# A change to a kernel

A Trainium2 kernel in raw Bass. Each change is traced through the code before it is run; then its result is given, and at the end why.

## The inputs

From the reference program:

~~~python
kernel_name = 'mk_hybrid_d1_jaxref_r8_8e816c'
~~~

The reference program's inputs, by name, type and shape:

~~~text
L0_attn_a_x: float32 [16, 256, 128]
L0_attn_a_Wq: float32 [128, 128]
L0_attn_a_bq: float32 [128]
L0_attn_a_Wk: float32 [128, 128]
L0_attn_a_bk: float32 [128]
L0_attn_a_Wv: float32 [128, 128]
L0_attn_a_bv: float32 [128]
L0_attn_a_Wo: float32 [128, 128]
L0_attn_a_bo: float32 [128]
L0_attn_a_W1: float32 [128, 512]
L0_attn_a_b1: float32 [512]
L0_attn_a_W2: float32 [512, 128]
L0_attn_a_b2: float32 [128]
L0_attn_a_g1: float32 [128]
L0_attn_a_beta1: float32 [128]
L0_attn_a_g2: float32 [128]
L0_attn_a_beta2: float32 [128]
L0_attn_b_Wq: float32 [128, 1024]
L0_attn_b_bq: float32 [1024]
L0_attn_b_Wk: float32 [128, 1024]
L0_attn_b_bk: float32 [1024]
L0_attn_b_Wv: float32 [128, 1024]
L0_attn_b_bv: float32 [1024]
L0_attn_b_Wo: float32 [1024, 128]
L0_attn_b_bo: float32 [128]
L0_ffn_Wqkv: float32 [384, 128]
L0_ffn_bqkv: float32 [384]
L0_ffn_Wo: float32 [128, 128]
L0_ffn_bo: float32 [128]
L0_ffn_g1: float32 [128]
L0_ffn_be1: float32 [128]
L0_ffn_g2: float32 [128]
L0_ffn_be2: float32 [128]
L0_ffn_Wg: float32 [8, 128]
L0_ffn_W1: float32 [8, 128, 512]
L0_ffn_b1: float32 [8, 512]
L0_ffn_W2: float32 [8, 512, 128]
L0_ffn_b2: float32 [8, 128]
~~~

## The kernel

This version passes the check below. Parts that the changes do not touch are left out, as marked.

~~~python
from contextlib import ExitStack
import numpy as np
import concourse.bass as bass
from concourse import mybir
F32 = mybir.dt.float32
I32 = mybir.dt.int32
U32 = mybir.dt.uint32
ALU = mybir.AluOpType
ACT = mybir.ActivationFunctionType
AX = mybir.AxisListType
P = 128
D = 128
S, B = 16, 256
T = S * B
NT = T // P
PAIRS = NT // 2
HA = 16
HM, DM = 4, 32
HB, DB = 16, 64
F = 512
FC = F // P
E = 8
ET = (T + E * (P - 1)) // P
EW = F + F + D
# ... lines 25 to 27 left out
PAY = 2 * D + 1
HAT = 0.125
ROW = 1.0 / (D * HAT)
EPS = 1e-5
NOWHERE = 1 << 20
GUARD_RUN = 4
PAYS = 5
# ... lines 35 to 47 left out
def after(eng, sem, count):
    if not (isinstance(count, int) and count <= 0):
        eng.wait_ge(sem, count)
def build(nc, A, out):
    ctx = ExitStack()
    with ctx:
        def sb(name, shape, dt=F32):
            return ctx.enter_context(nc.sbuf_tensor(name, shape, dt))
        def sem(name):
            return ctx.enter_context(nc.semaphore(name))
        bank = [ctx.enter_context(nc.psum_tensor(f"bank{b}", [P, 512], F32)) for b in range(4)]
        wide = ctx.enter_context(nc.psum_tensor("wide", [P, 2048], F32))
        bank += [wide[:, 512 * b:512 * (b + 1)] for b in range(4)]
        x1_dram = nc.dram_tensor("x1_dram", [T, D], F32)
        x2_dram = nc.dram_tensor("x2_dram", [T, D], F32)
# ... lines 63 to 73 left out
        minus4, eps4 = sb("minus4", [P, 4]), sb("eps4", [P, 4])
        mvs, nmean, var_m = sb("mvs", [P, 3, 4, 2]), sb("nmean", [P, 3, 4]), sb("var_m", [P, 3, 4])
# ... lines 76 to 101 left out
        g2f, b2f = sb("g2f", [P, D]), sb("b2f", [P, D])
# ... lines 103 to 108 left out
        we = sb("we", [P, E, EW])
# ... lines 110 to 113 left out
        xa = sb("xa", [P, NT, D])
# ... lines 115 to 118 left out
        rstd = sb("rstd", [P, 3, 6])
        shift = sb("shift", [P, 3, 4])
# ... lines 121 to 159 left out
        rows_e = sb("rows_e", [P, E * F])
        hid_f = sb("hid_f", [P, 2048])
        def parts(whole, *shapes):
# ... lines 163 to 172 left out
            assert at <= whole.shape[1], at
            return cut
        HALF = 3 * HB * DB
        wa_raw, wa1_raw, wf_raw, wf_t, wfo_raw, row_a2, fold_a = parts(
            early[:, HALF:], (3 * D,), (F,), (3, D), (3 * D,), (D,), (D + F + D,), (P,))
# ... lines 178 to 184 stand in the diff
        hid, = parts(hid_f, (2, FC, 2 * P))
        k_x, p_t = parts(early, (3, HM, 2 * P), (3, 4, 2 * HM, 32))
        _, q_s, p_c, s16, v_m = parts(late, (2 * P,), (3, 2 * P), (3, 2 * P), (3, 2 * HM, 16), (6, 2, P))
        zt_m, zg_t = zt[:, :, :, :].rearrange("p c n t -> p (c n) t"), z0[:, :, :, :].rearrange("p c n t -> p c (n t)")
        we_t, passed, rows_m, rows_c, ends_m = parts(late, (3, EW), (ET, 1 + E), (ET, E), (ET, E), (E, E))
        pay, = parts(rows_e, (PAYS, 2, PAY))
        zs, = parts(rows_e, (ZS, PAY))
        hid_e, = parts(hid_f, (3, FC, P))
# ... lines 193 to 199 left out
        def on(engine):
            def add(f):
                programs[engine].append(f)
                return f
            return add
        @on("gpsimd")
        def _(pool):
# ... lines 207 to 212 left out
            nc.gpsimd.memset(minus4[:, :], -1.0)
            nc.gpsimd.memset(eps4[:, :], EPS)
# ... lines 215 to 220 left out
            def select(out_, in_, pattern, base, mult, op, fill):
                return nc.gpsimd.affine_select(out=out_, in_=in_, compare_op=op, fill=fill, base=base,
                                               pattern=pattern, channel_multiplier=mult)
            select(ident[:, :], zero[:, 0:P], [[-1, P]], 0, 1, ALU.not_equal, 1.0).then_inc(const_step, 1)
            pool.wait_ge(const_step, 6)
            nc.gpsimd.tensor_scalar(centre[:, :], ident[:, :], 1.0, -1.0 / D, ALU.mult, ALU.add).then_inc(eyes_made, 1)
# ... lines 227 to 232 left out
            nc.gpsimd.tensor_scalar(rooms_up[:, :], rooms[:, :], 1.0, (1.0 - P) / 2, ALU.mult, ALU.add).then_inc(const_step, 1)
# ... lines 234 to 251 left out
        w_o_in = sem("w_o_in")
# ... lines 253 to 263 left out
        loads_a = [(row_a2[:, 0:D], row(a["bo"])), (row_a2[:, D:D + F], row(a["b1"])), (row_a2[:, D + F:], row(a["b2"])),
                   (wa_o[:, :], a["Wo"]), (wa1_raw[:, :], a["W1"]),
                   (wa2[:, :, :], a["W2"].rearrange("(c p) d -> p c d", p=P)),
# ... lines 267 to 275 stand in the diff
        loads_o += [(we[:, e, F:2 * F].rearrange("p (c d) -> p c d", c=FC),
                     f["W2"][e].rearrange("(c p) d -> p c d", p=P)) for e in range(E)]
        loads_o += [(bias_b[8 * m:8 * m + 8, :], b[v].rearrange("(c p) -> c p", p=P))
                    for m, v in enumerate(("bq", "bk", "bv"))]
        loads_o += [(bo[:, :], row(b["bo"]).to_broadcast([P, D])),
                    (wb_o[:, :, :], b["Wo"].rearrange("(c p) d -> p c d", p=P))]
        @on("sync")
        def _(sp):
            xs = a["x"].rearrange("s (h p) d -> p (s h) d", p=P)
            for n, (lo, hi) in enumerate(X_PARTS):
                sp.dma_start(xa[:, lo:hi, :], xs[:, lo:hi, :]).then_inc(x_back[n], 16)
# ... lines 287 to 290 left out
            for dst, src in loads_o:
                sp.dma_start(dst, src).then_inc(w_o_in, 16)
# ... lines 293 to 300 left out
        hat_kept = sem("hat_kept")
# ... lines 302 to 309 left out
        def folds(dve):
# ... lines 311 to 314 left out
            nc.vector.tensor_scalar(fold_a[:, :], centre[:, :], col[:, 0:1], col16[:, 1:2], ALU.mult, ALU.add)
            nc.vector.tensor_scalar(fold_f[:, :], centre[:, :], col[:, 2:3], col16[:, 3:4], ALU.mult,
                                    ALU.add).then_inc(folds_made, 1)
            nc.vector.tensor_reduce(out=pmask[:, :], in_=blk16.rearrange("p (q two c) -> p two q c", q=4, two=2)[:, :, :, 0],
                                    axis=AX.X, op=ALU.add).then_inc(fold_step, 1)
            nc.vector.memset(v_r[:, :, :, P:P + 1], 1.0).then_inc(ones_col, 1)
            nc.vector.tensor_reduce(out=b_low[:, :], in_=reached[:, :], axis=AX.X, op=ALU.add).then_inc(fold_step, 1)
# ... lines 322 to 324 left out
            nc.vector.tensor_scalar(token[:, :], token_f[:, :], b_low[:, 0:1], None, ALU.add).then_inc(tokens_made, 1)
        HAT_BANK, HAT_BANK_B = (4, 5), (6, 7)
        def hat(width, lhsT, rhs, bias, dst, **kw):
            return dict(width=width, parts=[(0, width, [(lhsT, rhs)] + ([(spread[:, :], bias)] if bias is not None else []))],
                        dst=dst, **kw)
        hats_a = [hat(3 * D, centre[:, :], wa_raw[:, :], row_a[:, :], wa_qkv[:, :]),
                  hat(D, centre[:, :], ident[:, :], row_a2[:, 0:D], ra0[:, :]),
                  hat(F, fold_a[:, :], wa1_raw[:, :], row_a2[:, D:D + F], wa1[:, :]),
                  hat(D, fold_a[:, :], ident[:, :], row_a2[:, D + F:], ra1[:, :])]
        N_A = len(hats_a)
        turned = [dict(width=3 * D, turns=[(n * D, wf_raw[:, n, :], ident[:, :]) for n in range(3)], dst=wf_t[:, :]),
                  dict(width=D, turns=[(0, wfo_raw[:, :], ident[:, :])], dst=wf_o[:, :]),
                  dict(width=E, turns=[(0, wg_raw[:, :], ident[0:E, 0:E])], dst=wg_t[:, :])]
# ... lines 338 to 345 stand in the diff
                           dst=cols_b[:, :, :].rearrange("p m c -> p (m c)")))
        hats_b = [dict(width=4 * P, dst=wb_t[:, m, c:c + 4, :], cols=cols_b[:, m, c:c + 4],
                        parts=[(n * P, P, [(wb_raw[:, m, (c + n) * P:(c + n + 1) * P], centre[:, :])])
                               for n in range(4)]) for m in range(3) for c in (0, 4)]
        N_T = N_A + len(hats_f) + len(hats_b)
# ... lines 351 to 353 left out
        for h0 in (0, 1, 8, 9):
            lo = DB * (h0 % 2)
            hats_b.append(dict(width=4 * P, dst=vo[:, h0:h0 + 7:2, :], scale=DB ** -0.5,
                               parts=[(n * P, P, [(wb_t[lo:lo + DB, 2, h0 // 2 + n, :], wb_o[lo:lo + DB, h0 // 2 + n, :])])
                                      for n in range(4)]))
# ... lines 359 to 364 stand in the diff
                to = hat_bank(n)
                after(pe, hat_kept, max(n - 1, job.get("after", 0)))
# ... lines 367 to 372 left out
        def with_bias(job):
            return "rows" in job or "cols" in job
        def hat_copies(eng, jobs, first, of_vector=False):
            for n, job in enumerate(jobs, first):
                if with_bias(job) != of_vector:
                    continue
                eng.wait_ge(hat_done, n + 1)
                after(eng, hat_kept, n)
                src = hat_bank(n)[:, 0:job["width"]]
                dst = job["dst"]
                def shaped(x):
                    return x.rearrange("p (n d) -> p n d", n=dst.shape[1]) if len(dst.shape) == 3 else x
                if "rows" in job:
                    copy = nc.vector.scalar_tensor_tensor(out=dst, in0=shaped(job["rows"]), scalar=ROW, in1=shaped(src),
                                                          op0=ALU.mult, op1=ALU.add)
                elif "cols" in job:
                    copy = nc.vector.tensor_tensor(dst, shaped(src), job["cols"].unsqueeze(2).to_broadcast([P, 4, P]),
                                                   ALU.add)
                else:
                    copy = nc.scalar.activation(dst, shaped(src), ACT.Copy, scale=job.get("scale", 1.0))
                copy.then_inc(hat_kept, 1)
# ... lines 394 to 400 left out
        def _(act):
            hat_copies(act, hats_a[:1], 0)
        def later_hats(body_no):
            return slice(body_no, body_no + 1) if isinstance(body_no, int) and 1 <= body_no < N_A else slice(0, 0)
        def tile(x, n):
            return x[:, bass.ds(n, 1), :].rearrange("p a d -> p (a d)")
        def both(x, n):
            return x[:, bass.ds(n * 2, 2), :]
# ... lines 409 to 412 left out
        def roots(pool, slot, body_no, lo, hi, made, step, rstd_made):
# ... lines 414 to 418 left out
            nc.gpsimd.tensor_tensor(spread_m[:, slot, 0, w], st[:, w, 2], st[:, w, 5], ALU.add).then_inc(step, 1)
            pool.wait_ge(step, body_no * 4 + 1)
            nc.gpsimd.tensor_tensor(mean[:, slot, :, w], both_m[:, slot, :, w], minus_half[:, :, w], ALU.mult)
            nc.gpsimd.tensor_scalar(spread_m[:, slot, 1, w], spread_m[:, slot, 0, w], 1.0 / D, EPS, ALU.mult,
                                    ALU.add).then_inc(step, 1)
            pool.wait_ge(step, body_no * 4 + 2)
            nc.gpsimd.tensor_tensor(spread_m[:, slot, 0, w], mean[:, slot, 1, w], mean[:, slot, 1, w],
                                    ALU.mult).then_inc(step, 1)
            pool.wait_ge(step, body_no * 4 + 3)
            nc.gpsimd.tensor_tensor(spread_m[:, slot, 0, w], spread_m[:, slot, 0, w], spread_m[:, slot, 1, w],
                                    ALU.add).then_inc(step, 1)
            pool.wait_ge(step, body_no * 4 + 4)
# ... lines 431 to 435 left out
        a_s = {n: sem("a_" + n) for n in (
# ... lines 437 to 453 left out
        def _(pe):
            g = a_s
            pe.wait_ge(hat_kept, 1)
            def body(i, s, has, lap):
# ... lines 458 to 460 left out
                if isinstance(i, int) and 3 <= i <= 5:
                    pe.wait_ge(hat_kept, min(i - 1, N_A) if i < 4 else N_A)
# ... lines 463 to 519 left out
                if has(5):
# ... lines 521 to 529 left out
                    last.then_inc(g["w2"], 1)
# ... lines 531 to 537 left out
        def _(act):
            g = a_s
            def body(i, s, has, lap):
# ... lines 541 to 547 left out
                if has(1):
                    act.wait_ge(g["kv_rows"], i)
                    rows = KV[:, :].rearrange("p (t n) -> p t n", t=2)
                    nc.scalar.activation(exp_k[:, l, :, :], rows[:, :, 0:P], ACT.Exp, bias=minus1[:, 0:1])
                    nc.scalar.activation(v_r[:, l, :, 0:P], rows[:, :, P:2 * P], ACT.Copy).then_inc(g["v"], 1)
# ... lines 553 to 569 left out
        def _(dve):
            g = a_s
            def body(i, s, has, lap):
                c, l = s % 2, (s - 1) % 2
                if has(6):
                    w2 = w2_bank(i - 6)
                    dve.wait_ge(g["w2"], i - 5)
# ... lines 577 to 586 left out
                if has(2):
                    dve.wait_ge(g["sums"], i - 1)
                    nc.vector.tensor_tensor(kv[:, c, 0, :], QM[:, 256:256 + P], blk8[:, :], ALU.mult)
                    nc.vector.tensor_scalar(kv[:, c, 1, :], blk8[:, :], QM[:, 256 + P:256 + P + 1], None,
                                            ALU.mult).then_inc(g["masked"], 1)
# ... lines 592 to 595 left out
                if has(0) or has(6):
                    dve.wait_ge(g["rstd"], i + 1)
# ... lines 598 to 607 left out
                if has(6):
# ... lines 609 to 611 left out
                    for t in range(2):
                        last = nc.vector.scalar_tensor_tensor(out=xout[:, c, t, :], in0=tmp[:, c, t, :],
                                                              scalar=rstd[:, c, 2 + t:3 + t], in1=xres[:, c, t, :],
                                                              op0=ALU.mult, op1=ALU.add)
                    last.then_inc(g["x1"], 1)
                if has(1):
                    dve.wait_ge(g["v"], i)
                    rows = KV[:, :].rearrange("p (t n) -> p t n", t=2)
                    nc.vector.scalar_tensor_tensor(out=k_r[:, l, :, :], in0=exp_k[:, l, :, :], scalar=1.0,
                                                   in1=rows[:, :, 0:P], op0=ALU.min, op1=ALU.max)
# ... lines 622 to 624 left out
                if has(2):
# ... lines 626 to 628 left out
                    nc.vector.tensor_tensor(att_t[:, c, :], ND[:, 0:256], den[:, c, :], ALU.mult).then_inc(g["att_t"], 1)
# ... lines 630 to 634 left out
                if isinstance(i, int) and i == 0:
                    folds(dve)
            dve.wait_ge(stats_init, 1)
            pipeline(dve, PAIRS, A_DEPTH, 2, body, A_FIRST)
        @on("gpsimd")
        def _(pool):
            g = a_s
            def body(i, s, has, lap):
                c = s % 2
                if has(0) or has(6):
                    made = [(g["stats2"], i - 5)] * has(6) + [(g["stats0"], i + 1)] * has(0)
                    roots(pool, c, i, 0, 4, made, g["step"], g["rstd"])
                if has(3):
                    roots(pool, c, i - 3, 4, 6, [(g["stats1"], i - 2)], g["step1"], g["rstd1"])
                if has(5):
                    if isinstance(i, int) and i == 5:
                        pool.wait_ge(w_a_in, 16 * len(loads_a))
                    after(pool, g["x1"], i - 6)
                    nc.gpsimd.tensor_tensor(xres[:, (s - 5) % 2, :, :], both(xa, i - 5), b2a[:, :].unsqueeze(1).to_broadcast([P, 2, D]),
                                            ALU.add).then_inc(g["xres"], 1)
            pipeline(pool, PAIRS, A_DEPTH, 2, body, A_FIRST)
        @on("sync")
        def _(sp):
            g = a_s
            rows = x1_dram[:, :].rearrange("(h p s) d -> p h s d", p=P, s=S)
            def body(i, s, has, lap):
                if has(6):
                    sp.wait_ge(g["x1"], i - 5)
                    sp.dma_start(rows[:, :, bass.ds(i - 6, 1), :].rearrange("p h a d -> p h (a d)"),
# ... lines 664 to 671 stand in the diff
            pe.wait_ge(a_s["tmp"], PAIRS - 1)
            pe.wait_ge(a_s["z1"], PAIRS)
# ... lines 674 to 686 stand in the diff
        m_s = {k: sem("m_" + k) for k in (
            "stats0", "stats1", "agg0", "agg1", "step", "rstd", "shift", "z0", "z1", "turned0", "turned1", "zt0", "zt1",
            "qv", "kk", "q", "k", "kd", "v", "s", "own", "max", "centred", "exp", "sum", "prob", "p_c", "att", "att_t", "wo",
            "wo_kept", "gate", "gate_read", "best", "seen", "gone0", "hot", "rank", "placed", "pos", "pay_x")}
        p_in = [sem(f"m_p_in{k}") for k in range(3)]
        sorted_ = [sem(f"m_sorted{k}") for k in range(PAYS)]
        wb_in = sem("wb_in")
# ... lines 694 to 699 stand in the diff
        def clear_k(pool, sem_, count):
# ... lines 701 to 707 stand in the diff
            @on("sync")
            def _(sp):
                g = m_s
                for sem_, count in stored_before:
                    sp.wait_ge(sem_, count)
                rows = src_dram[:, :].rearrange("(t p) d -> p t d", p=P)
                for k, (lo, hi) in enumerate(G_PARTS):
                    sp.dma_start(xa[:, lo:hi, :], rows[:, lo:hi, :]).then_inc(x_back[k], 16)
# ... lines 716 to 725 left out
                pipeline(sp, PAIRS, 1, 1, body, PAIRS)
            @on("tensor")
            def _(pe):
                g = m_s
                def body(i, s, has, lap):
# ... lines 731 to 790 left out
                    if has(6):
                        p = i - 6
                        pe.wait_ge(g["z1"], o + p + 1)
                        pe.wait_ge(g["zt0"], o + min(i + 1, PAIRS))
                        after(pe, g["zt1"], o + p)
                        for t in range(2):
                            last = nc.tensor.transpose(TT[:, 256 + t * P:256 + (t + 1) * P], pay[:, p % PAYS, t, 0:D], ident[:, :])
                        last.then_inc(g["turned1"], 1)
                    if has(4):
# ... lines 800 to 803 left out
                        for t in range(2):
                            for h in range(HM):
                                last = nc.tensor.matmul(AV[DM * h:DM * (h + 1), t * P:(t + 1) * P],
# ... lines 807 to 815 stand in the diff
                pipeline(pe, PAIRS, 9, 1, body, PAIRS)
                pe.wait_ge(g["placed"], o + PAIRS)
                nc.tensor.matmul(RB[:, 0:E], ones[:, :], gone[:, LAST, 1, :], start=True, stop=False)
                nc.tensor.matmul(RB[:, 0:E], ones[:, :], hot[:, LAST, 1, :], start=False, stop=True).then_inc(totals, 1)
            @on("scalar")
            def _(act):
                g = m_s
                def body(i, s, has, lap):
# ... lines 824 to 842 left out
                    if has(7):
                        p = i - 7
                        c, c3 = p % PAYS, p % 3
                        act.wait_ge(g["shift"], ob + p + 10)
                        if p >= PAYS:
                            act.wait_ge(sorted_[c], uses(p, PAYS, 32) - 32)
                        for t in range(2):
                            last = nc.scalar.activation(pay[:, c, t, 0:D], tmp[:, c3, t, :], ACT.Identity,
                                                        bias=shift[:, c3, 2 + t:3 + t], scale=rstd[:, c3, 2 + t:3 + t])
# ... lines 852 to 862 left out
                    if has(0):
                        act.wait_ge(g["shift"], ob + i + 1)
                        after(act, g["turned0"], o + i - 2)
                        for t in range(2):
                            last = nc.scalar.activation(z1[:, i % 3, t, :], tile(xa, i * 2 + t), ACT.Identity,
                                                        bias=shift[:, i % 3, t:t + 1], scale=rstd[:, i % 3, t:t + 1])
# ... lines 869 to 874 left out
                    if has(1):
# ... lines 876 to 881 left out
                            rows_h = slice(DM * h, DM * (h + 1))
                            last = nc.scalar.activation(k_x[rows_h, c, h, :], KB[rows_h, 0:256], ACT.Copy)
# ... lines 884 to 889 stand in the diff
                def body(i, s, has, lap):
                    scores = SB[:, 0:2 * HM * 32].rearrange("p (g two k) -> p g two k", two=2, k=16)
                    logits = GB[:, 0:2 * E].rearrange("p (t e) -> p t e", t=2)
                    weight = rank_w[:, :].unsqueeze(1).to_broadcast([P, 2, E])
                    if has(13):
                        p = i - 13
                        dve.wait_ge(g["best"], 2 * (o + p) + 2)
                        nc.vector.tensor_tensor(hot[:, p % 3, :, :], weight, best[:, :].unsqueeze(2).to_broadcast([P, 2, E]),
                                                ALU.is_equal).then_inc(g["gone0"], 1)
                    if has(8):
                        c = (i - 8) % 3
                        dve.wait_ge(g["sum"], 3 * (o + i - 8) + 2)
                        nc.vector.tensor_tensor(inv2[:, c, :, :], inv[:, c, :].unsqueeze(2).to_broadcast([P, 2 * HM, 2]),
                                                pmask[:, :].unsqueeze(1).to_broadcast([P, 2 * HM, 2]),
                                                ALU.mult).then_inc(g["sum"], 1)
                    if has(13):
                        p, c = i - 13, (i - 13) % 3
                        dve.wait_ge(g["gone0"], o + p + 1)
                        nc.vector.tensor_tensor(gone[:, c, 1, :], gone[:, c, 0, :], hot[:, c, 0, :],
                                                ALU.add).then_inc(g["hot"], 1)
# ... lines 910 to 917 left out
                    if has(8):
                        p, c = i - 8, (i - 8) % 3
                        dve.wait_ge(g["sum"], 3 * (o + p) + 3)
                        nc.vector.tensor_tensor(p_x[:, c, :, :, :],
                                                s16[:, c, :, :].unsqueeze(2).to_broadcast([P, 2 * HM, 2, 16]),
                                                inv2[:, c, :, :].unsqueeze(3).to_broadcast([P, 2 * HM, 2, 16]),
                                                ALU.mult).then_inc(g["prob"], 1)
                    if has(7):
                        p, c = i - 7, (i - 7) % 3
                        dve.wait_ge(g["own"], 2 * (o + p) + 1)
                        nc.vector.scalar_tensor_tensor(out=s16[:, c, :, :], in0=scores[:, :, 1, :], scalar=pmask[:, 1:2],
                                                       in1=s16[:, c, :, :], op0=ALU.mult, op1=ALU.add).then_inc(g["own"], 1)
# ... lines 930 to 939 stand in the diff
                        nc.vector.tensor_reduce(out=mx[:, c, :], in_=s16[:, c, :, :], axis=AX.X, op=ALU.max).then_inc(g["max"], 1)
                        dve.wait_ge(g["max"], o + p + 1)
                        nc.vector.tensor_tensor(s16[:, c, :, :], s16[:, c, :, :], mx[:, c, :].unsqueeze(2).to_broadcast([P, 2 * HM, 16]),
# ... lines 943 to 948 left out
                    if has(6):
# ... lines 950 to 954 left out
                        nc.vector.tensor_tensor(k_x[2 * DM:, c, 2:4, :], KB[2 * DM:, 0:256].unsqueeze(1).to_broadcast([2 * DM, 2, 256]),
                                                k_mask[2 * DM:, :].unsqueeze(2).to_broadcast([2 * DM, 2, 256]),
                                                ALU.mult).then_inc(g["kd"], 1)
                    if has(13):
                        p = i - 13
                        dve.wait_ge(g["rank"], o + p + 1)
                        nc.vector.tensor_tensor(place[:, :, :], RB[:, 0:2 * E].rearrange("p (t e) -> p t e", t=2),
                                                hot[:, p % 3, :, :], ALU.mult).then_inc(g["placed"], 1)
                    if has(12):
                        p = i - 12
                        after(dve, g["hot"], o + p)
                        nc.vector.tensor_tensor(gone[:, p % 3, 0, :], gone[:, (p - 1) % 3, 1, :], hot[:, (p - 1) % 3, 1, :], ALU.add)
                    if has(13):
                        p = i - 13
                        dve.wait_ge(g["placed"], o + p + 1)
                        if p >= 3:
                            dve.wait_ge(sorted_[(p - 3) % PAYS], uses(p - 3, PAYS, 32))
# ... lines 972 to 976 left out
                    if has(7):
                        p, c = i - 7, (i - 7) % 3
                        dve.wait_ge(g["exp"], o + p + 1)
                        nc.vector.tensor_reduce(out=sums[:, c, :], in_=s16[:, c, :, :], axis=AX.X, op=ALU.add).then_inc(g["sum"], 1)
                    if has(12):
                        p = i - 12
                        dve.wait_ge(g["best"], 2 * (o + p) + 1)
                        nc.vector.tensor_tensor(seen[:, :, :], logits, best[:, :].unsqueeze(2).to_broadcast([P, 2, E]),
                                                ALU.is_ge).then_inc(g["gate_read"], 1)
                        dve.wait_ge(g["gate_read"], o + p + 1)
                        nc.vector.tensor_tensor(seen[:, :, :], seen[:, :, :], weight, ALU.mult).then_inc(g["seen"], 1)
# ... lines 988 to 994 stand in the diff
                    if has(12):
                        p = i - 12
                        dve.wait_ge(g["seen"], o + p + 1)
                        nc.vector.tensor_reduce(out=best[:, :], in_=seen[:, :, :], axis=AX.X, op=ALU.max).then_inc(g["best"], 1)
                    if has(11):
# ... lines 1000 to 1005 stand in the diff
                        nc.vector.reciprocal(inv[:, c, :], sums[:, c, :]).then_inc(g["sum"], 1)
                    if has(0):
                        for k, (lo, _) in enumerate(G_PARTS):
                            if 2 * i == lo:
                                dve.wait_ge(x_back[k], 16 * (2 * n + 2))
# ... lines 1011 to 1016 stand in the diff
                if n > 0:
                    dve.wait_ge(totals, n)
# ... lines 1019 to 1023 left out
                pipeline(dve, PAIRS, 14, 1, body, PAIRS)
            @on("gpsimd")
            def _(pool):
                g = m_s
                def body(i, s, has, lap):
# ... lines 1029 to 1048 stand in the diff
                        nc.gpsimd.tensor_tensor(pay[:, p % PAYS, :, D:2 * D], both(xa, p),
                                                b2f[:, :].unsqueeze(1).to_broadcast([P, 2, D]), ALU.add).then_inc(g["pay_x"], 1)
                    if has(11):
                        p = i - 11
                        for made in ("z1", "pay_x", "pos"):
                            pool.wait_ge(g[made], o + p + 1)
                        for t in range(2):
                            nc.gpsimd.indirect_dma_start(
                                sorted_dram[n][:, :], bass.IndirectOffsetOnAxis(ap=pos[:, p % 3, t:t + 1], axis=0),
                                pay[:, p % PAYS, t, :], None).then_inc(sorted_[p % PAYS], 16)
                pipeline(pool, PAIRS, 12, 1, body, PAIRS)
        r_step, tabled = (sem("r_" + k) for k in ("step", "tabled"))
        R_STEPS = 19
        ROUND = 3.0 * 2 ** 29
        assert P == 128
        REPEAT = 16
        assert ET - NT < REPEAT <= NT
        def table(n):
            @on("vector")
            def _(dve):
# ... lines 1069 to 1073 left out
                def over_j(x):
                    return x.unsqueeze(1).to_broadcast([P, ET, E])
                dve.wait_ge(totals, n + 1)
                link(nc.vector.tensor_copy(room_end[:, :], bank[7][:, 0:E]))
# ... lines 1078 to 1082 left out
                link(nc.vector.tensor_tensor(ends_m[:, :, :], upto[:, :, :], n_tiles[:, :].unsqueeze(1).to_broadcast([P, E, E]),
                                             ALU.mult))
                link(nc.vector.tensor_reduce(out=ends[:, :], in_=ends_m[:, :, :], axis=AX.X, op=ALU.add))
                nc.vector.tensor_tensor(tile_off[:, :], rooms[:, :], n_tiles[:, :], ALU.add)
                link(nc.vector.tensor_scalar(beyond[:, :], tile_no[:, :], ends[:, E - 1:E], float(-REPEAT * P), ALU.is_ge,
                                             ALU.mult))
                link(nc.vector.tensor_tensor(tile_off[:, :], tile_off[:, :], ends[:, :], ALU.subtract))
                link(nc.vector.tensor_tensor(tile_of[:, :], tile_no[:, :], beyond[:, :], ALU.add))
                over_e = tile_of[:, :].unsqueeze(2).to_broadcast([P, ET, E])
                link(nc.vector.tensor_tensor(rows_m[:, :, :], over_e, over_j(tile_off[:, :]), ALU.add))
                link(nc.vector.tensor_tensor(passed[:, :, 1:], over_e, over_j(ends[:, :]), ALU.is_ge))
                link(nc.vector.tensor_tensor(rows_c[:, :, :], rows_m[:, :, :], over_j(room_last[:, :]), ALU.min))
                link(nc.vector.tensor_tensor(rows_c[:, :, :], rows_c[:, :, :], passed[:, :, 0:E], ALU.mult))
# ... lines 1096 to 1112 left out
        def experts(n, target):
# ... lines 1114 to 1118 left out
            def _(pool):
                g = e_s
                def body(i, s, has, lap):
# ... lines 1122 to 1124 left out
                    if has(3):
                        pool.wait_ge(g["var"], o + i - 2)
                        nc.gpsimd.tensor_tensor(rstd[:, s % 3, 0:1], var_e[:, s % 3, :], half_neg[:, 0:1],
                                                ALU.pow).then_inc(g["rstd"], 1)
# ... lines 1129 to 1135 left out
            def _(sp):
                g = e_s
                sp.wait_ge(tabled, n * 2 + 1)
                for k in range(PAYS):
                    sp.wait_ge(sorted_[k], 32 * (n + 1) * len(range(k, PAIRS, PAYS)))
# ... lines 1141 to 1148 left out
            def _(pe):
                g = e_s
                def body(i, s, has, lap):
# ... lines 1152 to 1170 left out
                    if has(2):
                        pe.wait_ge(g["relu_a"], o + i - 1)
                        pe.wait_ge(g["relu_b"], o + i - 1)
                        pe.wait_ge(g["w2"], o + i - 1)
                        after(pe, g["tmp"], o + i - 4)
                        for m in range(FC):
                            nc.tensor.matmul(VB[c2][:, 0:P], hid_e[:, c2, m, :], we_t[:, c2, F + m * P:F + (m + 1) * P],
                                             start=(m == 0), stop=False)
                        nc.tensor.matmul(VB[c2][:, 0:P], zt[:, c2, 0, 0:P], we_t[:, c2, 2 * F:], start=False,
# ... lines 1180 to 1182 left out
            def _(act):
                g = e_s
                def body(i, s, has, lap):
# ... lines 1186 to 1193 left out
                    if has(0):
                        after(act, g["hid_b"], o + i - 2)
                        e = act.value_load(owner[0:1, bass.ds(i, 1)], min_val=0, max_val=E - 1)
# ... lines 1197 to 1202 stand in the diff
                g = e_s
                def body(i, s, has, lap):
                    c, c1 = s % 3, (s - 1) % 3
# ... lines 1206 to 1217 left out
                    if has(4):
                        dve.wait_ge(g["rstd"], o + i - 3)
                        nc.vector.scalar_tensor_tensor(out=tmp[:, c1, 0, :], in0=VB[c1][:, 0:P], scalar=mv[:, c1, 0:1],
                                                       in1=g2f[:, :], op0=ALU.subtract, op1=ALU.mult).then_inc(g["tmp"], 1)
                    if has(3):
                        dve.wait_ge(g["agg"], o + i - 2)
                        nc.vector.tensor_scalar_add(var_e[:, c, :], mv[:, c, 1:2], EPS).then_inc(g["var"], 1)
                    if has(4):
# ... lines 1226 to 1229 left out
                        nc.vector.tensor_tensor(dest[:, c1, :], row[:, 2 * D:].bitcast(U32), drop[:, bass.ds(i, 1)], ALU.add).then_inc(g["dest"], 1)
                        nc.vector.scalar_tensor_tensor(out=xout[:, c1, 0, :], in0=tmp[:, c1, 0, :],
                                                       scalar=rstd[:, c1, 0:1], in1=row[:, D:2 * D], op0=ALU.mult,
                                                       op1=ALU.add).then_inc(g["y"], 1)
                    if has(0):
                        after(dve, g["v"], o + i - 2)
                        nc.vector.tensor_copy(we_t[:, c, F:], we[:, bass.ds(e, 1), F:].rearrange("p a n -> p (a n)"))\
                            .then_inc(g["w2"], 1)
                dve.wait_ge(tabled, n * 2 + 2)
                pipeline(dve, ET, 5, ZS, body, FIRST)
        def block_b():
            b_s = {k: sem("b_" + k) for k in (
                "stats0", "step", "rstd", "z0", "z", "turned", "zt", "gram", "gram_kept", "xw", "xw_kept", "fac", "fac_kept",
# ... lines 1243 to 1245 left out
            def stored_to(k, count):
                return count + (16 * (PAIRS // 2) if k < 2 else 0)
            DEPTH, FIRST = 4, 7
            TB, MB, OB = bank[0], bank[1], bank[2]
# ... lines 1250 to 1252 left out
            def _(sp):
                for k in range(3):
                    sp.wait_ge(stored[k], times(k, 3, 1))
                rows = x2_dram[:, :].rearrange("(t p) d -> p t d", p=P)
                for k, (lo, hi) in enumerate(G_PARTS):
                    sp.dma_start(xa[:, lo:hi, :], rows[:, lo:hi, :]).then_inc(x_back[k], 16)
# ... lines 1259 to 1266 left out
            def _(pool):
                g = b_s
                def body(i, s, has, lap):
                    roots(pool, s % 3, i, 0, 2, [(g["stats0"], i + 1)], g["step"], g["rstd"])
                    pool.wait_ge(g["z0"], i + 1)
                    nc.gpsimd.tensor_tensor(z1[:, s % 3, :, :], z0[:, s % 3, :, :], hats[:, :, :], ALU.add).then_inc(g["z"], 1)
# ... lines 1273 to 1275 left out
            def _(pe):
                g = b_s
                def body(i, s, has, lap):
# ... lines 1279 to 1305 left out
                    if has(2):
                        pe.wait_ge(g["xw_kept"], i - 1)
                        after(pe, g["fac_kept"], i - 2)
                        for h in range(HB):
                            lo = DB * (h % 2)
# ... lines 1311 to 1336 left out
            def _(dve):
                g = b_s
                def body(i, s, has, lap):
# ... lines 1340 to 1346 left out
                    if has(3):
                        dve.wait_ge(g["m"], i - 2)
                        nc.vector.tensor_tensor(m_sb[:, c, :], MB[:, 0:P], bo[:, :], ALU.add).then_inc(g["m_kept"], 1)
                    if has(0):
                        dve.wait_ge(g["rstd"], i + 1)
# ... lines 1352 to 1357 left out
                    if has(3):
                        dve.wait_ge(g["out"], i - 2)
                        after(dve, b_stored[c], stored_to(c, lap(3) * 16))
                        nc.vector.tensor_tensor(xout[:, c, :, :], OB[:, 0:256].rearrange("p (t d) -> p t d", t=2),
                                                both(xa, i - 3), ALU.add).then_inc(g["x3"], 1)
                dve.wait_ge(w_o_in, 16 * len(loads_o))
# ... lines 1364 to 1371 left out
        def _(sp):
            sp.wait_ge(m_s["s"], PAIRS)
# ... lines 1374 to 1428 left out
~~~

## The check

Each version is built for the chip and then run in the instruction-level simulator with its race detector on. The run must end, and the outputs must be finite and agree with the reference within bounds. A version can fail by a data race, a semaphore race, a deadlock, NaN or inf, wrong values, a read of memory that it has not written, or a refusal by the build. The simulator fills memory that was never written with NaN and refuses most reads of bytes that still belong to an earlier tile. The race detector takes semaphore waits and drains, with what follows from them, as order. Queue order serves between TensorE's matmuls and transposes, except in the row-tile case below; on another engine it does not order a compute instruction's write after an earlier compute instruction's read, whatever the distance. It also counts as data races, when nothing orders them, two engines on one PSUM bank and 32-partition quadrant, reads included; two matmuls from different row tiles of one tiling mode into one bank and quadrant; and two Pool instructions in which different Q7 cores both read or both write the same 16 partitions, the cores being counted from each operand's start partition. A wait on an engine's compute instruction covers its earlier compute instructions. Most reads of SBUF or PSUM bytes last written under another tensor's name are refused, padding included.

## Change 1, to the kernel above

~~~diff
--- before.py
+++ after.py
@@ -178,7 +178,7 @@
         bias_b, fold_f = parts(late, (P,), (P,))
         wb_raw, wb_t = parts(early, (3, HB * DB), (3, HB // 2, D))
         bias_b2, row_f, row_a = parts(rows_f, (E * D,), (4 * D,), (3 * D,))
-        bias_b1 = rows_e
+        bias_b1 = [rows_e[:, 0:E // 2 * F], hid_f[:, 0:E // 2 * F]]
         row_f, row_a, row_a2 = row_f[0:1], row_a[0:1], row_a2[0:1]
         k_r, exp_q, exp_k, kv, den, xres = parts(
             early[:, 0:HALF], (2, 2, P), (2, 2 * P), (2, 2, P), (2, 2, P), (2, 2 * P), (2, 2, D))
@@ -267,9 +267,11 @@
                    (col[:, 0:1], column(a["g1"])), (col[:, 1:2], column(a["beta1"])),
                    (col[:, 2:3], column(f["g1"])), (col[:, 3:4], column(f["be1"])),
                    (g2a[:, :], row(a["g2"]).to_broadcast([P, D])), (b2a[:, :], row(a["beta2"]).to_broadcast([P, D]))]
+        def bias_rows(half):
+            return f["b1"].rearrange("(h e) n -> h (e n)", h=2)[half:half + 1].to_broadcast([P, E // 2 * F])
         loads_o = [(wf_raw[:, :, :], f["Wqkv"].rearrange("(c p) d -> p c d", p=P)), (wfo_raw[:, :], f["Wo"]),
                    (wg_raw[:, :], f["Wg"]), (row_f[:, 0:3 * D], row(f["bqkv"])), (row_f[:, 3 * D:], row(f["bo"])),
-                   (bias_b1[:, :], f["b1"].rearrange("(a e) n -> a (e n)", a=1).to_broadcast([P, E * F])),
+                   (bias_b1[0], bias_rows(0)),
                    (bias_b2[:, :], f["b2"].rearrange("(a e) n -> a (e n)", a=1).to_broadcast([P, E * D])),
                    (g2f[:, :], row(f["g2"]).to_broadcast([P, D])), (b2f[:, :], row(f["be2"]).to_broadcast([P, D]))]
         loads_o += [(we[:, e, 0:F], f["W1"][e]) for e in range(E)]
@@ -338,8 +340,8 @@
         hats_f = turned + [hat(3 * D, centre[:, :], wf_t[:, :], row_f[:, 0:3 * D], wf_qkv[:, :], after=N_A + 1),
                            hat(D, centre[:, :], ident[:, :], row_f[:, 3 * D:], rf0[:, :]),
                            hat(E, fold_f[:, :], wg_t[:, :], None, wg[:, :], after=N_A + 3)]
-        hats_f += [hat(F, fold_f[:, :], we[:, e, 0:F], None, we[:, e, 0:F], rows=bias_b1[:, e * F:(e + 1) * F])
-                   for e in range(E)]
+        hats_f += [hat(F, fold_f[:, :], we[:, e, 0:F], None, we[:, e, 0:F],
+                       rows=bias_b1[e // 4][:, e % 4 * F:(e % 4 + 1) * F]) for e in range(E)]
         hats_f += [hat(4 * D, fold_f[:, :], ident4, None, we[:, e:e + 4, 2 * F:], rows=bias_b2[:, e * D:(e + 4) * D])
                    for e in (0, 4)]
         hats_f.append(dict(width=3 * HB // 2, turns=[(0, bias_b[0:24, :], ident[0:24, 0:24])], scale=ROW,
@@ -359,6 +361,8 @@
         N_F = N_A + len(hats_f)
         N_HATS = N_F + len(hats_b)
         def hat_bank(n):
+            if N_A + 10 <= n < N_F:
+                return bank[1 + n % 2]
             return bank[(HAT_BANK if n < N_A else HAT_BANK_B)[n % 2]]
         def hat_products(pe, jobs, first):
             for n, job in enumerate(jobs, first):
@@ -664,8 +668,9 @@
                                  xout[:, s % 2, :, :]).then_inc(a_stored[s % 2], 16)
             pipeline(sp, PAIRS, A_DEPTH, 2, body, A_FIRST)
         HATS_FIRST = 10
-        HATS_SOON = {1: (10, 12), 2: (12, 14), 3: (14, 16), 4: (16, 17)}
-        assert len(hats_f) == HATS_SOON[4][1]
+        HATS_LATE = {PAIRS + 1: (10, 11), PAIRS + 2: (11, 12), PAIRS + 3: (12, 13), PAIRS + 4: (13, 14), PAIRS + 5: (14, 16),
+                     PAIRS + 6: (16, 17)}
+        assert len(hats_f) == HATS_LATE[PAIRS + 6][1]
         @on("tensor")
         def _(pe):
             pe.wait_ge(w_o_in, 16 * len(loads_o))
@@ -674,13 +679,16 @@
             hat_products(pe, hats_f[:HATS_FIRST], N_A)
         @on("scalar")
         def _(act):
+            act.wait_ge(w_o_in, 16 * len(loads_o))
+            act.wait_ge(a_s["w2"], PAIRS)
+            act.dma_start(bias_b1[1], bias_rows(1)).then_inc(w_o_in, 16)
             hat_copies(act, hats_f[:HATS_FIRST], N_A)
         @on("vector")
         def _(dve):
             dve.wait_ge(w_o_in, 16 * len(loads_o))
             hat_copies(dve, hats_f[:HATS_FIRST], N_A, of_vector=True)
         def hats_between(n, i):
-            lo, hi = HATS_SOON[i] if n == 0 and isinstance(i, int) and i in HATS_SOON else (0, 0)
+            lo, hi = HATS_LATE[i] if n == 0 and i in HATS_LATE else (0, 0)
             return hats_f[lo:hi], N_A + lo
         G_PARTS = ((0, 2), (2, 12), (12, 22), (22, 32))
         assert len(G_PARTS) == len(X_PARTS)
@@ -694,6 +702,7 @@
         totals, cleared = sem("m_totals"), sem("m_cleared")
         LAST = (PAIRS - 1) % 3
         M_BODIES = PAIRS + 9
+        PAY_X_BY_DVE, MEANS_BY_DVE = PAIRS - 4, PAIRS - 5
         def clear_p(dve, hats):
             dve.wait_ge(hat_kept, hats)
             nc.vector.memset(p_t[:, :, :, :], 0.0).then_inc(p_cleared, 1)
@@ -701,7 +710,7 @@
             pool.wait_ge(sem_, count)
             nc.gpsimd.memset(k_x[:, :, :, :], 0.0).then_inc(k_cleared, 1)
         def attention_block(n, src_dram, stored_before):
-            o, ob = n * PAIRS, n * M_BODIES
+            o, ob, os_, oa = n * PAIRS, n * M_BODIES, n * (MEANS_BY_DVE + 9), n * (2 * PAIRS - MEANS_BY_DVE)
             TT, QV, KB, SB, WO, AV, GB, RB = (bank[k] for k in range(8))
             def uses(pair, slots, each):
                 return each * (n * len(range(pair % slots, PAIRS, slots)) + pair // slots + 1)
@@ -807,9 +816,9 @@
                                                         v_m[:, p % 6, t, DM * h:DM * (h + 1)], p_t[:, c, :, t * HM + h, :],
                                                         start=True, stop=True)
                         last.then_inc(g["att"], 1)
+                    if n == 0 and i == PAIRS + 1:
+                        pe.wait_ge(g["v"], o + PAIRS)
                     hat_products(pe, *hats_between(n, i))
-                    if n == 0 and i == 5:
-                        pe.wait_ge(hat_kept, N_F)
                 if n == 0:
                     pe.wait_ge(hat_kept, N_A + HATS_FIRST)
                     pe.wait_ge(a_s["tmp"], PAIRS)
@@ -884,6 +893,7 @@
                         last.then_inc(g["k"], 1)
                     hat_copies(act, *hats_between(n, i - 1))
                 pipeline(act, PAIRS, 8, 1, body, PAIRS)
+                hat_copies(act, *hats_between(n, PAIRS + 6))
             @on("vector")
             def _(dve):
                 g = m_s
@@ -930,10 +940,19 @@
                     if has(11):
                         p, c = i - 11, (i - 11) % 3
                         dve.wait_ge(g["stats1"], o + p + 1)
-                        after(dve, g["step"], ob + p + 7)
+                        after(dve, g["step"], os_ + min(p + 7, MEANS_BY_DVE + 9))
+                        if p >= MEANS_BY_DVE:
+                            after(dve, g["rstd"], ob + p + 7)
+                            after(dve, g["shift"], ob + p + 7)
                         for k in (2, 3):
                             last = nc.vector.bn_aggr(mvs[:, c, k, :], stats[:, c, k, :])
-                        last.then_inc(g["agg1"], 1)
+                        if p < MEANS_BY_DVE:
+                            last.then_inc(g["agg1"], 1)
+                        else:
+                            last.then_inc(g["agg0"], 1)
+                            dve.wait_ge(g["agg0"], oa + PAIRS + p - MEANS_BY_DVE + 1)
+                            nc.vector.tensor_scalar_add(var_m[:, c, 2:], mvs[:, c, 2:, 1], EPS)
+                            nc.vector.tensor_scalar_mul(nmean[:, c, 2:], mvs[:, c, 2:, 0], -1.0).then_inc(g["agg1"], 1)
                     if has(7):
                         p, c = i - 7, (i - 7) % 3
                         dve.wait_ge(g["own"], 2 * (o + p) + 2)
@@ -988,7 +1007,7 @@
                     if has(1):
                         p, c = i - 1, (i - 1) % 3
                         dve.wait_ge(g["stats0"], o + p + 1)
-                        after(dve, g["step"], ob + p - 2)
+                        after(dve, g["step"], os_ + p - 2)
                         for k in (0, 1):
                             last = nc.vector.bn_aggr(mvs[:, c, k, :], stats[:, c, k, :])
                         last.then_inc(g["agg0"], 1)
@@ -1000,6 +1019,9 @@
                         p = i - 11
                         nc.vector.tensor_copy(pay[:, p % PAYS, :, 2 * D:].rearrange("p t a -> p (t a)").bitcast(U32),
                                               token[:, p * 2:(p + 1) * 2])
+                        if p >= PAY_X_BY_DVE:
+                            nc.vector.tensor_tensor(pay[:, p % PAYS, :, D:2 * D], both(xa, p),
+                                                    b2f[:, :].unsqueeze(1).to_broadcast([P, 2, D]), ALU.add).then_inc(g["pay_x"], 1)
                     if has(7):
                         p, c = i - 7, (i - 7) % 3
                         dve.wait_ge(g["sum"], 3 * (o + p) + 1)
@@ -1011,6 +1033,8 @@
                             elif 2 * i < lo < 2 * i + 2:
                                 dve.wait_ge(x_back[k], 16 * (2 * n + 2))
                         bn([tile(xa, i * 2), tile(xa, i * 2 + 1)], i % 3, 0, g["stats0"])
+                    if n == 0 and i == PAIRS + 7:
+                        dve.wait_ge(w_o_in, 16 * (len(loads_o) + 1))
                     hat_copies(dve, *hats_between(n, i - 6), of_vector=True)
                     if n == 0 and i == 1:
                         clear_p(dve, N_A + HATS_FIRST)
@@ -1029,20 +1053,21 @@
                     if has(0) or has(9):
                         w, c = slice(0 if has(0) else 2, 4 if has(9) else 2), i % 3
                         if has(0):
-                            pool.wait_ge(g["agg0"], o + i + 1)
+                            pool.wait_ge(g["agg0"], oa + i + 1)
                             after(pool, g["z0"], o + i - 2)
                         if has(9):
                             pool.wait_ge(g["agg1"], o + i - 8)
                             after(pool, g["z1"], o + i - 11)
-                        nc.gpsimd.tensor_tensor(var_m[:, c, w], mvs[:, c, w, 1], eps4[:, w], ALU.add)
-                        nc.gpsimd.tensor_tensor(nmean[:, c, w], mvs[:, c, w, 0], minus4[:, w], ALU.mult).then_inc(g["step"], 1)
-                        pool.wait_ge(g["step"], ob + i + 1)
+                        if i - 9 < MEANS_BY_DVE:
+                            nc.gpsimd.tensor_tensor(var_m[:, c, w], mvs[:, c, w, 1], eps4[:, w], ALU.add)
+                            nc.gpsimd.tensor_tensor(nmean[:, c, w], mvs[:, c, w, 0], minus4[:, w], ALU.mult).then_inc(g["step"], 1)
+                            pool.wait_ge(g["step"], os_ + i + 1)
                         nc.gpsimd.tensor_tensor(rstd[:, c, w], var_m[:, c, w], half_neg[:, w], ALU.pow).then_inc(g["rstd"], 1)
                         pool.wait_ge(g["rstd"], ob + i + 1)
                         nc.gpsimd.tensor_tensor(shift[:, c, w], nmean[:, c, w], rstd[:, c, w], ALU.mult).then_inc(g["shift"], 1)
                     if n == 0 and i == 0:
                         clear_k(pool, a_s["x1"], PAIRS)
-                    if has(8):
+                    if has(8) and i - 8 < PAY_X_BY_DVE:
                         p = i - 8
                         if p >= PAYS:
                             pool.wait_ge(sorted_[p % PAYS], uses(p, PAYS, 32) - 32)
@@ -1197,6 +1222,8 @@
                         nc.scalar.activation(we_t[:, c, 0:F], we[:, bass.ds(e, 1), 0:F].rearrange("p a n -> p (a n)"),
                                              ACT.Copy).then_inc(g["w1"], 1)
                 act.wait_ge(tabled, n * 2 + 2)
+                if n == 0:
+                    act.wait_ge(hat_kept, N_F)
                 pipeline(act, ET, 2, 3, body, 6)
             @on("vector")
             def _(dve):
~~~

### Trace

1. The hunks, in order.
   - `bias_b1` becomes two 2048-column halves, in `rows_e` and `hid_f`.
   - `bias_rows(half)` is added, and `loads_o` loads half 0 only.
   - The eight `rows=` operands select their half.
   - `hat_bank` sends n = 14..20 to banks 1 and 2.
   - `HATS_LATE` moves hats 10..16 to bodies 17..22.
   - The scalar queue issues the load of half 1, which increments `w_o_in`.
   - `MEANS_BY_DVE` = 11 and `PAY_X_BY_DVE` = 12 appear, with bases `os_` = 20n and `oa` = 21n.
   - PE waits for `v` at body 17 and drops its wait for `hat_kept` N_F.
   - Scalar gains a trailing `hat_copies`.
   - Vector takes over means for p >= 11 and `pay_x` for p >= 12.
   - Pool skips those parts.
   - Scalar waits for N_F in experts.

2. Shapes. E*F = 4096, so each half is 2048 columns, and `hid_f` is exactly 2048 wide. `b1` viewed as `[2, 2048]`, one row broadcast to P, matches. Hats 6..9 (e = 0..3) read half 0 and 10..13 (e = 4..7) read half 1. The first ten hats therefore never touch `hid_f`.

3. Does the new DMA overwrite `hid` while block A reads it? `hid` fills `hid_f`, and its readers are the second product's matmuls, whose `last.then_inc(g["w2"], 1)` counts pairs. `act.wait_ge(a_s["w2"], PAIRS)` precedes the DMA. That closes it.

4. Can `w_o_in` be met by mixed DMA increments? Scalar waits for 16*len(loads_o) before adding 16, so all old transfers have landed. Vector waits for 16*(len(loads_o)+1) at body 23, where `hats_between(n, 17)` first reads half 1. Each threshold has one meaning.

5. Does `pay` destroy half 0? It covers 5*2*257 = 2570 columns of `rows_e`. Vector finishes reading half 0 in `hats_f[:10]`, before its attention bodies. Scalar's first `pay` write waits for `shift` count 10, which descends from Vector's `agg0` and `agg1`. Pool's `pay_x` at body 8 follows the same chain. Ordered.

6. Copy placement. PE bodies run to 23, Scalar to 22, Vector to 28. Vector executes hats 10..15 at bodies 23..27. Hat 16 has neither `rows` nor `cols`, so Scalar copies it. Its body would have to be 23, which the 8-stage pipeline lacks, so the added trailing `hat_copies(act, *hats_between(n, PAIRS + 6))` supplies it. No copy is missing.

7. Deadlock from the late products?
   - n = 14 at PE body 17 needs `hat_kept` 13, already reached.
   - n = 16 at body 19 needs 15, from Vector body 23.
   - n = 19 at body 21 needs 18, from Vector body 26. That body's rank input is pair 13, PE body 21, issued before the hats at the end of the body.
   - n = 20 at body 22 needs 19, from Vector body 27. Its rank pair is 14 (body 22, stage 8) and its gate pair is 15, apparently stage 7 of body 22, also ahead of the hats.

   The stage numbers of gate and rank are in lines left out. With the spacing the ordinary pipeline implies, no cycle forms.

8. Banks 1 and 2 are QV and KB. The Trainium skill's PSUM page makes any two engines in one bank and quadrant a collision, reads included. Before n = 14, PE waits for `v` at 16. The readers counted by `q`, `k` and `kd` feed the score operands, and the products are placed at the end of body 17. The score stage's waits are in lines left out. The explicit `v` wait fits the value operand being needed only by the later AV stage. No printed line leaves a reader exposed.

9. Bank reuse within the late group: n = 16 waits for n = 14 kept, and n = 20 waits for 19, so n = 18 was read. For experts, PE no longer waits for N_F, and Scalar's read of n = 20 in bank 1 is followed by Scalar's N_F wait before it produces `w1`. Whether an earlier expert transpose writes bank 1 depends on bank choices left out.

10. `late` columns 0:256 hold `bias_b` and `fold_f`, kept clear of `q_s` and the rest by the leading `(2 * P,)`. `we_t` slot 0 overlays them. Its columns 0:F are written by Scalar after `hat_kept` N_F. Vector writes columns F onward, outside 0:256. `we` for e = 4..7 is read by Scalar after the same wait, and Vector's copy follows `tabled`. `hid_e` writers on Scalar also follow N_F.

11. Step counts. Pool bodies 0..19 increment `step`, 20 per block, matching `os_`. For p = 11, the slot's previous reader is pair 8 in body 17, count 18 = p + 7. For p = 13 it is pair 10, body 19, count 20. From p = 14 the previous mean reader is Vector itself, and the new `rstd` wait at p + 7 covers Pool body p + 6, which waited for that pair's `agg1`. The `rstd` and `shift` waits at p + 7 protect `var_m` and `nmean`, read by Pool's `pow` and `shift` instructions.

12. `agg0` counts. Stage 1 gives 16 by body 16, and five more come from body 22 on, for a total of 21 = 2*16-11. Vector waits for 16+p-11+1: 17 at p = 11, 21 at p = 15. `agg1` rides on `nmean` and covers `var_m` before it. Pool body p+9 uses the same slot modulo 3, and Vector's EPS and -1.0 match Pool's constants. In block 1 the bases 20 and 21 continue exactly.

13. `pay_x` now has two incrementing engines. Pool gives p = 0..11, the last in body 19. Vector gives p = 12 in body 23. Could Vector overtake? Its `rstd` 19 wait reaches only Pool body 18, which is not enough. Earlier in body 23, though, `has(12)` handles pair 11's logits. They need `turned1`, hence Scalar's `z1` for pair 11, which waited for `shift` 21, meaning Pool body 20. That lies after body 19's `pay_x`, so the increments are ordered. Block 1's Pool follows its own wait for 16.

14. Does Vector's `pay` write hit an active scatter? For p = 12 the slot held pair 7. In body 23, `has(13)` has p = 10 and waits for `sorted_[(p - 3) % PAYS]`, pair 7, in full. For p = 15 it is pair 10 in body 26. The DMA page requires the full completion count, and `uses(..., 32)` gives both transfers. `b2f` arrived under `w_o_in`, and Pool's scatter waits for `pay_x`.

15. Forecast. Counts, slots and copies agree. The remaining doubt is storage or banks whose lifetime grew (bank 1 into experts, `rows_f`), where deciding lines are omitted. The riskiest new access is the dual-engine `pay_x` handoff, closed by the pair-11 logits chain through `shift` 21. A pass is the likelier result.

Verdict before the run: it passes the check (chance of passing: 77 in 100).

### Result

The version passed the check. It also gave the right result on a Trainium2 chip.

## Why change 1 passed

A near version failed with a semaphore race:

~~~text
SemaphoreRace: Activation (I-2968) increments semaphore 106:w_o_in from 480 to 496 and is not ordered after PE (I-9219)'s wait for it >= 480, which can be met by SP (I-65) (incremented it to 48), SP (I-66) (incremented it to 64), SP (I-67) (incremented it to 80), SP (I-68) (incremented it to 96), SP (I-69) (incremented it to 112), SP (I-70) (incremented it to 128), SP (I-71) (incremented it to 144), SP (I-72) (incremented it to 160), SP (I-73) (incremented it to 176), SP (I-74) (incremented it to 192), SP (I-75) (incremented it to 208), SP (I-76) (incremented it to 224), SP (I-77) (incremented it to 240), SP (I-78) (incremented it to 256), SP (I-79) (incremented it to 272), SP (I-80) (increm [cut]
~~~

From that version to this one:

~~~diff
--- before.py
+++ after.py
@@ -680,4 +680,5 @@
         @on("scalar")
         def _(act):
+            act.wait_ge(w_o_in, 16 * len(loads_o))
             act.wait_ge(a_s["w2"], PAIRS)
             act.dma_start(bias_b1[1], bias_rows(1)).then_inc(w_o_in, 16)
~~~

The fragile place is the counter `w_o_in`, which a second queue now increments. `loads_o` has 9 + 8 + 8 + 3 + 2 = 30 loads, so `pe.wait_ge(w_o_in, 16 * len(loads_o))` waits for 480. The added scalar load raises the counter by another 16.

In the near version only `act.wait_ge(a_s["w2"], PAIRS)` stood before that load. It orders the load after block A's second products, not after all the increments of the SP loads or PE's wait. The detector then has the load's 16 able to stand in for SP increments that Activation is not known to be ordered after, and so to help meet PE's wait for 480. The message names this pair: the Activation increment from 480 to 496 is not ordered after PE's wait for >= 480.

The one differing line, `act.wait_ge(w_o_in, 16 * len(loads_o))`, holds the load back until all 480 SP counts are in. The new increment can no longer help meet a wait for 480, although it need not follow PE's wait in time. Vector's later `dve.wait_ge(w_o_in, 16 * (len(loads_o) + 1))` waits for 496 and therefore needs both groups.

The rule on ordering increments with waits comes from the check and the message. The Trainium skill's DMA page gives the same hazard for DMAs in flight that share a semaphore: one transfer's early completions can fill another's count. The near version on a chip: not run.

The trace in hindsight. Step 4 decided it: it asks whether DMA increments can mix and closes on the exact line that the near version lacks. Step 15 ranks a different handoff as riskiest, which the near run does not bear out, though that handoff's counts recount correctly.

Steps 3, 7, 8 and 9 rest partly on left-out lines: the readers of `hid`, the gate and rank stages, the score waits and the expert banks. The pass settles these doubts for the simulator. The correct chip run is consistent with that, but does not prove every ordering there.

To carry over. When a second queue adds a DMA increment to a semaphore that others wait on at the old total, check that the new DMA is ordered either after the increments that make up that total, as when its own queue has waited for it, or after those waits. A wait on unrelated work does not stop the new counts from filling in for missing ones.
